# A change to a kernel

A Trainium2 kernel in raw Bass. Each change is traced through the code before it is run; then its result is given, and at the end why.

## The inputs

The reference program's inputs, by name, type and shape:

~~~text
x: float32 [6250, 256]
src: int32 [100000]
dst: int32 [100000]
edge_type_16: int32 [100000]
L0_gnn_relvectors: float32 [16, 256]
L0_gnn_w_ih: float32 [768, 256]
L0_gnn_w_hh: float32 [768, 256]
L0_gnn_b_ih: float32 [768]
L0_gnn_b_hh: float32 [768]
L0_ffn_sW1: float32 [256, 256]
L0_ffn_sb1: float32 [256]
L0_ffn_sW2: float32 [256, 128]
L0_ffn_sb2: float32 [128]
L0_ffn_sW3: float32 [128, 256]
L0_ffn_sb3: float32 [256]
L0_ffn_eW1: float32 [4, 256, 128]
L0_ffn_eb1: float32 [4, 128]
L0_ffn_eW2: float32 [4, 128, 64]
L0_ffn_eb2: float32 [4, 64]
L0_ffn_eW3: float32 [4, 64, 256]
L0_ffn_eb3: float32 [4, 256]
L0_ffn_gW: float32 [256, 4]
L0_ffn_gb: float32 [4]
L1_gnn_W: float32 [256, 256]
L1_gnn_b: float32 [256]
L1_ffn_Wr: float32 [256, 8]
L1_ffn_br: float32 [8]
L1_ffn_ln_g: float32 [8, 256]
L1_ffn_ln_b: float32 [8, 256]
L1_ffn_W1: float32 [8, 256, 1024]
L1_ffn_b1: float32 [8, 1024]
L1_ffn_W2: float32 [8, 1024, 256]
L1_ffn_b2: float32 [8, 256]
~~~

## The kernel

This version passes the check below. Parts that the changes do not touch are left out, as marked.

~~~python
from contextlib import ExitStack
import concourse.bass as bass
from concourse import mybir
F32 = mybir.dt.float32
BF16 = mybir.dt.bfloat16
FR = mybir.dt.float32r
I32 = mybir.dt.int32
ALU = mybir.AluOpType
ACT = mybir.ActivationFunctionType
AX = mybir.AxisListType.X
ds = bass.ds
P = 128
# ... lines 13 to 18 left out
NPAD = NT * P
GW = 4
GROUPS = NT // GW
# ... lines 22 to 28 left out
PASS = BLOCKS + M
# ... lines 30 to 32 left out
BIG = float(1 << 20)
# ... lines 34 to 38 left out
E1 = 8
TT = 256
SUB = TT // P
CAP = NPAD + TT
YB = 4
ECOLS = CAP // P
LCOLS = E1 * ECOLS + SUB
TURN_CREDIT = 3
CREDIT = 1
LOOP = "the loop's bounds and the edge windows keep it inside"
def program(nc, a, out):
    assert NT == GROUPS * GW + 1 and EP * EJ * P >= NE and BLOCKS % M == 0 and PASS % M == 0
    def narrow(value, low, high):
        return nc.s_assert_within(value, low, high, skip_runtime_bounds_check_because=LOOP)
    with ExitStack() as ctx:
# ... lines 54 to 59 left out
        table1 = nc.dram_tensor("table1", (NPAD, PARTS * D), BF16).ap()
        table2 = nc.dram_tensor("table2", (NPAD, PARTS * D), BF16).ap()
        normal = nc.dram_tensor("normal", (NPAD, D), F32).ap()
        results = nc.dram_tensor("results", (2 * NPAD + TT, D), F32).ap()
# ... lines 64 to 74 left out
        lists = sb("lists", [1, 3 * E1 + 1], I32)
        ts_idx = sb("ts_idx", [P, GW, E1], F32)
        def x_cols(first, count):
            return x_res[:, ds(first * D, count * D)]
# ... lines 79 to 97 left out
        def settled(eng):
            eng.sem_inc(waits_passed, 1)
        def halves(w):
            return [(half, 2 * half, min(2, w - 2 * half)) for half in range((w + 1) // 2)]
        class Chain:
            def __init__(self, eng, name, per):
                self.eng, self.sem, self.per = eng, sem(name), per
            def begin(self, round_):
                base = round_ * self.per
                self.base, self.n = base if isinstance(base, int) else self.eng.snap(base), 0
            def link(self, instruction):
                self.n += 1
                instruction.then_inc(self.sem, 1)
                self.eng.wait_ge(self.sem, self.base + self.n)
            def end(self):
                assert self.n <= self.per, self.n
                if self.n < self.per:
                    self.eng.sem_inc(self.sem, self.per - self.n)
# ... lines 116 to 120 left out
        def ln_variance(dve, chain, var_ready, w, w0, stats_, mean_var_):
            settled(dve)
# ... lines 123 to 125 left out
            settled(dve)
# ... lines 127 to 145 left out
        Wr = sb("Wr", [P, C, E1], F32, graph)
        gcnT = sb("gcnT", [P, C, D], F32, graph)
        br = sb("br", [1, E1], F32, graph)
# ... lines 149 to 185 left out
        iw = [sb(f"iw{n}", [P, n_], I32, setup) for n, n_ in enumerate((P, NT, NT * EJ, EJ, GW * E1))]
# ... lines 187 to 213 left out
        def table1_groups(eng, stages):
            with eng.Fori(0, GROUPS // 2) as pair:
# ... lines 216 to 247 left out
        with nc.Block() as block:
            @block.sync
            def _(sp):
                sp.wait_ge(edges_clear, 1)
                full = NE // (EJ * P)
                left = NE - full * EJ * P
                for n, name in enumerate(("dst", "src", "edge_type_16")):
                    e = a[name]
                    sp.dma_start(edge_i[n][0:full, :],
                                 e[0:full * EJ * P].rearrange("(p c) -> p c", p=full)).then_inc(edges_loaded, 16)
                    sp.dma_start(edge_i[n][full:full + 1, 0:left],
                                 e[full * EJ * P:NE].rearrange("(p c) -> p c", p=1)).then_inc(edges_loaded, 16)
                sp.dma_start(x_res[:, 0:(NT - 1) * D].rearrange("p (t d) -> p t d", d=D),
                             a["x"][0:(NT - 1) * P, :].rearrange("(t p) d -> p t d", p=P)).then_inc(x_loaded, 16)
                sp.dma_start(x_res[0:N - (NT - 1) * P, (NT - 1) * D:NT * D],
                             a["x"][(NT - 1) * P:N, :]).then_inc(x_tail_loaded, 16)
                sp.sem_inc(s_left, CREDIT + 1)
                sp.wait_ge(lohi_ready, 2)
                sp.dma_start(free_after[:, :], free_i[0:NT, :]).then_inc(free_stored, 16)
                def store(g, w, buffers):
                    part_ = buffers[5]
                    sp.wait_ge(s_lo, TURN_CREDIT + 2 * g + (2 if w > 1 else 1))
                    sp.dma_start(table1[ds(g * W, w * P), :].rearrange("(t p) d -> p t d", p=P),
                                 part_[:, 0:w, :]).then_inc(s_out, 16)
                    sp.wait_ge(s_out, 16 * g + 16)
                    sp.sem_inc(s_left, 1)
                table1_groups(sp, lambda g, w, buffers: [lambda: store(g, w, buffers)])
                sp.wait_ge(free_stored, 16)
            @block.gpsimd
            def _(pool):
# ... lines 278 to 281 left out
                nc.gpsimd.iota(iw[4][:, :], pattern=[[0, GW], [1, E1]], base=0, channel_multiplier=0).then_inc(iotas, 1)
# ... lines 283 to 295 left out
            def _(act):
                n = 0
                def load(dst, src):
                    nonlocal n
                    n += 1
                    act.dma_start(dst, src, allow_slow_non_contiguous=True).then_inc(loads_done, 16)
# ... lines 302 to 326 left out
                weights["loads"] = n
                def stages(g, w, buffers):
                    _, mean_var_, stdev_, _, h4_, part_, rest_ = buffers
                    def high():
                        for half, lo, k in halves(w):
                            act.wait_ge(s_h, g + 1)
                            act.wait_ge(s_left, g + CREDIT)
# ... lines 334 to 347 left out
                for dst, blocks in ((wihT, 6), (whhT, 6)):
                    for c in range(C):
                        for j0 in range(0, blocks, 4):
# ... lines 351 to 353 left out
                            nc.scalar.activation(dst[0][:, c, j0 * P:(j0 + k) * P], bank[(turned - 1) % 6][:, 0:k * P],
                                                 ACT.Copy).then_inc(raw_high, 1)
                act.wait_ge(consts_ready, 4)
                act.sem_inc(s_mid, TURN_CREDIT)
                act.sem_inc(s_lo, TURN_CREDIT)
# ... lines 359 to 361 left out
            def _(dve):
                chain = Chain(dve, "setup_chain", 96)
                chain.begin(0)
# ... lines 365 to 375 left out
                nc.vector.tensor_copy(ts_idx[:, :, :], iw[4][:, :].rearrange("p (t j) -> p t j", j=E1))
# ... lines 377 to 391 left out
                chain.link(nc.vector.scalar_tensor_tensor(ov2[0:EP], wlow[0:EP], float(P), low, ALU.add, ALU.is_gt))
# ... lines 393 to 399 left out
                for n in range(3):
                    dst = (dstT, srcT, typeT)[n]
                    c0 = 0 if n == 1 else U
                    view = dst[:, c0:c0 + CHUNKS].rearrange("p (k j) -> p j k", j=EJ)
# ... lines 404 to 418 left out
                first, last, seen, bump, nth, top, spare_a, spare_b = (tables[:, k, :] for k in range(8))
# ... lines 420 to 432 left out
                chain.link(nc.vector.scalar_tensor_tensor(spare_b, upto[0:1, 0:NT], float(SPAN), last, ALU.mult, ALU.add))
# ... lines 434 to 439 left out
                chain.link(nc.vector.tensor_tensor(bump, first, seen, ALU.is_lt))
                chain.link(nc.vector.tensor_copy(nth, bump))
                nth = scan(nth, spare_b, ALU.add)
                chain.link(nc.vector.scalar_tensor_tensor(top, nth, float(PASS), last, ALU.mult, ALU.add))
                chain.link(nc.vector.tensor_scalar(top[:, 0:1], top[:, 0:1], 0.0, None, ALU.max))
                top = scan(top, first, ALU.max)
                chain.link(nc.vector.tensor_scalar(last, nth, float(PASS), 1.0, ALU.mult, ALU.subtract))
                chain.link(nc.vector.tensor_tensor(last, last, bump, ALU.mult))
                chain.link(nc.vector.tensor_tensor(top[:, 0:NT - 1], top[:, 0:NT - 1], last[:, 1:NT], ALU.max))
                chain.link(nc.vector.tensor_scalar(top[:, NT - 1:NT], nth[:, NT - 1:NT], float(PASS), float(BLOCKS - 1),
# ... lines 450 to 457 left out
                chain.link(nc.vector.tensor_scalar(last, nth, -float(PASS), 1.0, ALU.mult, ALU.add))
                nc.vector.tensor_tensor(windows[:, 2 * NT + 1:3 * NT], last[:, 1:NT], top[:, 0:NT - 1], ALU.add)
                chain.link(nc.vector.tensor_scalar(early[:, :], windows[:, NT:2 * NT], float(MH), None, ALU.min))
                nc.vector.memset(at_block[0:NT, 1, :], 1.0)
                chain.link(nc.vector.tensor_tensor(nth, nth, bump, ALU.subtract))
                chain.link(nc.vector.scalar_tensor_tensor(bump[:, 1:NT], nth[:, 1:NT], -float(PASS), top[:, 0:NT - 1],
# ... lines 464 to 470 left out
                nc.vector.tensor_scalar(at_block[0:NT, 0, :], upto[0:NT, :], float(M), col[0:NT, 0:1],
# ... lines 472 to 476 left out
                def columns(first):
                    return ident[0:G_ROWS, first:first + E0].unsqueeze(2).to_broadcast([G_ROWS, E0, 64])
# ... lines 479 to 482 left out
                dve.wait_ge(loads_done, 16 * weights["loads"])
# ... lines 484 to 491 left out
                for dst, blocks in ((wihT, 6), (whhT, 6)):
                    for c in range(C):
                        for j0 in range(0, blocks, 4):
# ... lines 495 to 498 left out
                            nc.vector.tensor_tensor(dst[1][:, c, o], bank[(turned - 1) % 6][:, 0:k * P],
                                                    dst[0][:, c, o].bitcast(F32), ALU.subtract).then_inc(raw_copied, 1)
# ... lines 501 to 509 left out
                def stages(g, w, buffers):
                    stats_, mean_var_, stdev_, rstd_, h4_, part_, rest_ = buffers
                    def variance():
                        variance_chain.begin(g)
                        ln_variance(dve, variance_chain, s_var, w, g * GW, stats_, mean_var_)
                    def normalise():
                        rstd_chain.begin(g)
                        ln_rstd_(dve, rstd_chain, s_std, g, w, stdev_, rstd_)
                        nc.vector.tensor_copy(ln_mean[:, ds(g * GW, w)], mean_var_[:, 0:w, 0])
                        nc.vector.tensor_copy(ln_rstd[:, ds(g * GW, w)], rstd_[:, 0:w])
# ... lines 520 to 536 left out
            def _(pe):
# ... lines 538 to 567 left out
                pe.wait_ge(loads_done, 16 * weights["loads"])
# ... lines 569 to 592 left out
        def window_first(eng, t):
            return eng.value_load(windows[0:1, ds(t, 1)], min_val=0, max_val=NT * PASS)
        def ring(eng, n, blocks):
            return narrow(eng.snap((n % blocks) * U), 0, (blocks - 1) * U)
        def pool_chunks(pool, q):
            count = pool.value_load(passes[0:1, 0:1], min_val=1, max_val=NT)
            with pool.Fori(0, count) as p:
                pool.dma_start(frees[:, :], free_after[ds(p, 1), :]).then_inc(q.frees, 16)
                pool.wait_ge(q.frees, p * 16 + 16)
                settled(pool)
                def ready(i, blocks):
                    pool.wait_ge(q.landed[i % M], p * (BLOCKS // M * 16 * U) + (i // M + 1) * (16 * U))
                    pool.sem_inc(q.rows_ready, blocks)
                for i in range(BLOCKS):
                    pool.wait_ge(q.used, pool.value_load(frees[0:1, i:i + 1], min_val=1, max_val=NT * (PASS + 1) + MH))
                    settled(pool)
# ... lines 609 to 613 left out
                    if i > 0:
                        ready(i - 1, 1)
                ready(BLOCKS - 1, 1 + PASS - BLOCKS)
        def dve_onehots(dve, q, t, late):
            if late:
                blocks = dve.value_load(windows[0:1, ds(t + NT, 1)], min_val=1, max_val=PASS + 1)
                with dve.If(blocks > MH):
                    dve_onehots_of(dve, q, t, MH, blocks)
            else:
                dve_onehots_of(dve, q, t, 0, dve.value_load(early[0:1, ds(t, 1)], min_val=1, max_val=MH))
        def dve_onehots_of(dve, q, t, j0, j1):
            before = dve.snap(window_first(dve, t) + t)
            first = dve.value_load(windows[0:1, ds(t + 2 * NT, 1)], min_val=0, max_val=PASS)
            base = tbase[:, ds(t, 1)]
            def block_onehots(j):
                n = dve.snap(before + j)
                k = narrow(dve.snap((first + j) * U), 0, KCOLS - U)
                slot = ring(dve, n, MH)
                dve.wait_ge(q.used, n + 1)
                last = nc.vector.scalar_tensor_tensor(
                    onehot[:, ds(slot, U), :], iota_row[:, :].unsqueeze(1).to_broadcast([P, U, P]), base,
                    dstT[:, ds(k, U)].unsqueeze(2).to_broadcast([P, U, P]), ALU.add, ALU.is_equal)
                if q.with_types:
                    last = nc.vector.tensor_tensor(
                        typehot[:, ds(slot, U), :], iota_row[:, 0:RELS].unsqueeze(1).to_broadcast([P, U, RELS]),
                        typeT[:, ds(k, U)].unsqueeze(2).to_broadcast([P, U, RELS]), ALU.is_equal)
                last.then_inc(q.hot, 1)
            with dve.Fori(j0, j1) as j:
                block_onehots(j)
        def pe_window(pe, q, t, acc):
            first = window_first(pe, t)
            blocks = pe.value_load(windows[0:1, ds(t + NT, 1)], min_val=1, max_val=PASS + 1)
# ... lines 646 to 648 left out
            with pe.Fori(0, blocks) as j:
                m = pe.snap(first + j)
                n = pe.snap(m + t)
                slot, hot_slot = ring(pe, m, M), ring(pe, n, MH)
                row0 = narrow(pe.snap(slot * (PARTS * D)), 0, (M - 1) * U * PARTS * D)
                hot0 = narrow(pe.snap(hot_slot * P), 0, (MH - 1) * U * P)
                type0 = narrow(pe.snap(hot_slot * RELS), 0, (MH - 1) * U * RELS) if q.with_types else None
                pe.wait_ge(q.hot, n + 1)
                pe.wait_ge(q.rows_ready, m + 1)
                for s in range(U):
                    hot = hots[:, ds(hot0 + s * P, P)]
                    for part_ in range(PARTS):
                        last = nc.tensor.matmul(acc[:, 0:D], hot, ring_rows[:, ds(row0 + (s * PARTS + part_) * D, D)],
                                                start=False, stop=False, skip_group_check=True)
                    if q.with_types:
                        last = nc.tensor.matmul(acc[:, D:width], hot, types[:, ds(type0 + s * RELS, RELS)],
# ... lines 665 to 676 left out
        def router_buffers(name, where):
            f = {k: sb(f"{name}_{k}", [P, GW, E1], F32, where) for k in ("lg", "ex", "p", "c", "eq1", "eq2", "p2")}
# ... lines 679 to 726 left out
        def pe_d1(pe, g, w):
# ... lines 728 to 746 left out
            def products(acc, o, terms, begin, end, waits=()):
                steps = [(w_half, m_half, k) for w_, m_ in terms
                         for w_half, m_half in ((w_[0], m_[0]), (w_[1], m_[0]), (w_[0], m_[1])) for k in range(C)]
                for at, (w_half, m_half, k) in enumerate(steps):
# ... lines 751 to 753 left out
                    last = nc.tensor.matmul(acc, w_half[:, k, o:o + P], m_half[:, k, 0:n],
                                            start=begin and at == 0, stop=end and at == len(steps) - 1)
# ... lines 756 to 778 left out
        def turn(g, w, b0, b1, ready, done, pe):
            pe.wait_ge(S[ready], g + 1)
# ... lines 781 to 814 left out
        def pe_d4(pe, g, w):
# ... lines 816 to 826 left out
            def l3(half_of, j, weight, begin, end):
                for half, lo, k in halves(w):
                    for i in range(lo, lo + k):
                        last = nc.tensor.matmul(bank[3 + half][:, (i - lo) * D:(i - lo + 1) * D],
                                                half_of[:, j, i * P:(i + 1) * P], weight, start=begin and i == lo,
# ... lines 832 to 910 left out
        def act_d5(act, g, w):
# ... lines 912 to 916 left out
            for half, lo, k in halves(w):
                act.wait_ge(S["r1_done"], CREDIT + 2 * g + half + 1)
# ... lines 919 to 924 left out
            act.wait_ge(S["lo_done"], CREDIT + 2 * g + 2)
            act.dma_start(table2[ds(first_window(g) * P, w * P), :].rearrange("(t p) d -> p t d", p=P),
                          part[:, 0:w, :]).then_inc(S["table2_out"], 16)
        def normalised(dve, g, w):
            dve.wait_ge(S["hT_ps"], g)
            for i in range(w):
                t = first_window(g) + i
                last = nc.vector.tensor_scalar(h4_in[:, i, :], x_cols(t, 1), ln_mean[:, ds(t, 1)], ln_rstd[:, ds(t, 1)],
# ... lines 933 to 940 left out
        def dve_d1(dve, chain, g, w):
            n = w * P
            chain.begin(g)
# ... lines 944 to 947 left out
            nc.vector.reciprocal(inv_deg[:, ds(first_window(g), w)], deg[:, 0:w])
# ... lines 949 to 964 left out
        def dve_d2(dve, chain, g, w):
# ... lines 966 to 971 left out
            if not (isinstance(g, int) and g == 0):
                dve.wait_ge(S["hi_done"], CREDIT + 2 * g)
            ln_apply(first_window(g), w).then_inc(S["h1_ready"], 1)
        def dve_d3(dve, chain, g, w):
# ... lines 976 to 995 left out
            dve.sem_inc(S["gates_ready"], 1)
# ... lines 997 to 1015 left out
        def dve_d5(dve, chain, g, w):
            if not (isinstance(g, int) and g == GROUPS):
                normalised(dve, g + 1, GW)
            for half, lo, k in halves(w):
                dve.wait_ge(S["hi_done"], CREDIT + 2 * g + half + 1)
                dve.wait_ge(S["lo_done"], CREDIT + 2 * g)
# ... lines 1022 to 1037 left out
        def run_graph(gather, steps, eng):
# ... lines 1039 to 1043 left out
            with eng.Fori(2, GROUPS + 1) as g:
# ... lines 1045 to 1050 left out
        def dve_gather(dve, q, evacuate):
            def gather(g, i):
# ... lines 1053 to 1058 left out
                else:
                    with dve.If(t + 1 < NT):
                        dve_onehots(dve, q, narrow(t + 1, 0, NT - 1), False)
                evacuate(dve, g, i)
            return gather
        with nc.Block() as block:
# ... lines 1065 to 1068 left out
            def _(pe):
                pe.sem_inc(q1.used, MH)
# ... lines 1071 to 1073 left out
            def _(act):
                act.sem_inc(S["hi_done"], CREDIT)
                act.sem_inc(S["lo_done"], CREDIT)
                act.dma_start(spare[:, 0:1], zeros[:, 0:1], allow_slow_non_contiguous=True).then_inc(S["table2_out"], 16)
                run_graph(lambda g, i: None,
                          [lambda g, w, f=f: f(act, g, w) for f in (act_d1, act_d2, act_d3, act_d4, act_d5)], act)
                act.wait_ge(S["table2_out"], 16 * (GROUPS + 2))
            @block.vector
            def _(dve):
                chain = Chain(dve, "layer0_chain", 64)
                dve.sem_inc(S["r1_done"], CREDIT)
                for at in (G_ONE, G_AGAIN + E0):
                    nc.vector.memset(gate_rows[:, :, at:at + 1].bitcast(F32), 1.0)
                normalised(dve, 0, 1)
                run_graph(dve_gather(dve, q1, evacuate1),
                          [lambda g, w, f=f: f(dve, chain, g, w) for f in (dve_d1, dve_d2, dve_d3, dve_d4, dve_d5)], dve)
        layer0.close()
        ffn = ctx.enter_context(ExitStack())
        W1 = sb("W1", [P, C, H], F32, ffn)
        W2 = sb("W2", [P, HC, D], F32, ffn)
        W1_high, W1_low = ([sb(f"W1_{n}0", [P, C, H], FR, ffn)] for n in ("high", "low"))
        W2_high, W2_low = ([sb(f"W2_{n}0", [P, HC, D], FR, ffn)] for n in ("high", "low"))
        b2 = [sb(f"b2_{b}", [P, D], F32, ffn) for b in range(2)]
        b1 = [sb(f"b1_{b}", [P, HC], F32, ffn) for b in range(2)]
        lng = [sb(f"lng_{b}", [P, 2 * C], F32, ffn) for b in range(2)]
        names = ("raw_loaded small_loaded first_raw_loaded first_small_loaded high_ready weights_ready b2_known xs_loaded xs_turned ys_clear rows_known xe_high "
                 "xe_ready g1_ps gelu_done hid_high hid_ready y_ps y_ready y_out expert_done").split()
        X = {n: sem("x_" + n) for n in names}
        SMALL = 4
        def expert_loads(b, e):
            raw = ((W1[:, :, :], a["L1_ffn_W1"][ds(e, 1), :, :].rearrange("a (c p) h -> p (a c) h", p=P)),
                   (W2[:, :, :], a["L1_ffn_W2"][ds(e, 1), :, :].rearrange("a (c p) h -> p (a c) h", p=P)))
            small = ((b1[b][:, :], a["L1_ffn_b1"][ds(e, 1), :].rearrange("a (c p) -> p (a c)", p=P)),
                     (b2[b][:, :], a["L1_ffn_b2"][ds(e, 1), :].to_broadcast([P, D])),
                     (lng[b][:, 0:C], a["L1_ffn_ln_g"][ds(e, 1), :].rearrange("a (c p) -> p (a c)", p=P)),
                     (lng[b][:, C:2 * C], a["L1_ffn_ln_b"][ds(e, 1), :].rearrange("a (c p) -> p (a c)", p=P)))
            assert len(small) == SMALL
# ... lines 1111 to 1121 stand in the diff
            nc.scalar.activation(W2_high[b][:, :, :], W2[:, :, :], ACT.Copy).then_inc(X["high_ready"], 1)
        def dve_split(dve, b, e):
# ... lines 1124 to 1130 stand in the diff
        layer1 = ctx.enter_context(ExitStack())
        rows, onehot, spare, stats, mean_var, stdev, rstd = layer_buffers(1, layer1)
        f1 = router_buffers("f1", layer1)
        xnT = sb("xnT", [P, C, W], F32, layer1)
        sums4 = sb("sums4", [P, GW, D], F32, layer1)
        sumsT = sb("sumsT", [P, C, W], F32, layer1)
        gcn_b = sb("gcn_b", [P, D], F32, layer1)
        filled = sb("filled", [P, NT], F32, layer1)
        chosen = sb("chosen", [P, GW, E1], F32, layer1)
        rank = sb("rank", [P, GW, E1], F32, layer1)
        total = sb("total", [P, GW, E1], F32, layer1)
        region = sb("region", [P, E1], F32, layer1)
        count = sb("count", [P, E1], F32, layer1)
        pos_f = sb("pos_f", [P, GW, 2], F32, layer1)
        pos = sb("pos", [P, 2 * GW], I32, layer1)
        high = sb("high", [P, 2 * GW], I32, layer1)
        high_f = sb("high_f", [P, 2 * GW], F32, layer1)
        low_f = sb("low_f", [P, 2 * GW], F32, layer1)
        place_f = sb("place_f", [P, NT * 2], F32, layer1)
        xn = sb("xn", [P, GW, D], F32, layer1)
        iota_cols = sb("iota_cols", [P, LCOLS], F32, layer1)
        spare_to = sb("spare_to", [P, LCOLS], F32, layer1)
        lowhot = sb("lowhot", [P, 2 * GW, P], F32, layer1)
        highhot = sb("highhot", [P, 2 * GW, LCOLS - SUB], F32, layer1)
        q2 = Gather("g2", table2, False)
        names = ("gcn_b_loaded filled_ready sumsT_ps sumsT_sb gcn_ps var std xn_ready xnT_ps xnT_sb logit_ps lg_ready ex_ready chosen_ready rank_ps "
                 "cols_ready spares_ready xn_out lists_hot listed").split()
        R = {n: sem("r_" + n) for n in names}
        def pe_e0(pe, g, w):
            pe.wait_ge(q2.evacuated, first_window(g) + w)
            for c in range(C):
# ... lines 1162 to 1173 left out
        def pe_e1(pe, g, w):
# ... lines 1175 to 1182 left out
            for i in range(w):
                o = slice(i * E1, (i + 1) * E1)
# ... lines 1185 to 1190 left out
        def pe_e2(pe, g, w):
            flat = chosen[:, 0:w, :].rearrange("p t e -> p (t e)")
            pe.wait_ge(R["chosen_ready"], g + 1)
            nc.tensor.matmul(bank[2][:, W // 4:W // 4 + w * E1], ustrict[:, :], flat, start=True, stop=True)
            nc.tensor.matmul(bank[2][:, W // 2:W // 2 + w * E1], ones[:, :], flat, start=True, stop=True).then_inc(R["rank_ps"], 1)
        def pe_e3(pe, g, w):
            first, last_ = isinstance(g, int) and g == 0, isinstance(g, int) and g == GROUPS
            for k in range(2 * w):
                pe.wait_ge(R["lists_hot"], first_window(g) * 2 + k + 1)
                nc.tensor.matmul(bank[3][:, 0:LCOLS - SUB], lowhot[:, k, :], highhot[:, k, :],
                                 start=first and k == 0, stop=last_ and k == 2 * w - 1,
# ... lines 1202 to 1208 left out
        def act_e1(act, g, w):
# ... lines 1210 to 1214 left out
            act.dma_start(normal[ds(first_window(g) * P, w * P), :].rearrange("(t p) d -> p t d", p=P),
# ... lines 1216 to 1218 left out
        def dve_e1(dve, chain, g, w):
            if isinstance(g, int) and g == 0:
                dve_split(dve, 0, 0)
            chain.begin(g)
# ... lines 1223 to 1225 left out
            for i in range(w):
                t = first_window(g) + i
                last = nc.vector.scalar_tensor_tensor(x_cols(t, 1), gcn_b[:, :], filled[:, ds(t, 1)], x_cols(t, 1),
# ... lines 1229 to 1240 left out
        def dve_e2(dve, chain, g, w):
            dve.wait_ge(R["logit_ps"], g + 1)
            router_logits(f1, chain, bank[2][:, 0:w * E1], w, E1).then_inc(R["lg_ready"], 1)
            dve.wait_ge(R["ex_ready"], g + 1)
            router_choice(f1, chain, w, E1)
# ... lines 1246 to 1248 left out
            wts = row_wt[:, ds(first_window(g) * 2, w * 2)].rearrange("p (t s) -> p t s", s=2)
# ... lines 1250 to 1253 left out
        def dve_e3(dve, chain, g, w):
            eq = [f1[k][:, 0:w, :] for k in ("eq1", "eq2")]
            dve.wait_ge(R["rank_ps"], g + 1)
            nc.vector.tensor_copy(rank[:, 0:w, :], bank[2][:, W // 4:W // 4 + w * E1].rearrange("p (t e) -> p t e", e=E1))
            chain.link(nc.vector.tensor_copy(total[:, 0:w, :], bank[2][:, W // 2:W // 2 + w * E1].rearrange("p (t e) -> p t e", e=E1)))
# ... lines 1259 to 1269 left out
            chain.link(nc.vector.scalar_tensor_tensor(low_f[:, 0:2 * w], high_f[:, 0:2 * w], -float(P), flat,
                                                      ALU.mult, ALU.add))
            if isinstance(g, int) and g == 0:
                dve.wait_ge(R["cols_ready"], 2)
            else:
                dve.wait_ge(R["listed"], first_window(g) * 2)
            for k in range(2 * w):
                nc.vector.tensor_scalar(lowhot[:, k, :], iota_row[:, :], low_f[:, k:k + 1], None, ALU.is_equal)
                nc.vector.tensor_scalar(highhot[:, k, :], iota_cols[:, 0:LCOLS - SUB], high_f[:, k:k + 1],
                                        place_f[:, ds(first_window(g) * 2 + k, 1)], ALU.is_equal,
                                        ALU.mult).then_inc(R["lists_hot"], 1)
            chain.end()
        def evacuate2(dve, g, i):
            t = first_window(g) + i
            acc = BANKS2[i] if not (isinstance(t, int) and t == 0) else BANKS2[GW - 1]
            dve.wait_ge(q2.done, t + 1)
            if not (isinstance(g, int) and g == 0):
                dve.wait_ge(R["sumsT_ps"], g)
            nc.vector.tensor_scalar(sums4[:, i, :], acc[:, 0:D], inv_deg[:, ds(t, 1)], None,
                                    ALU.mult).then_inc(q2.evacuated, 1)
        with nc.Block() as block:
            @block.gpsimd
            def _(pool):
                nc.gpsimd.iota(from_list[:, :], pattern=[[1, LCOLS]], base=0,
                               channel_multiplier=0).then_inc(R["cols_ready"], 1)
                nc.gpsimd.iota(to_list[:, :], pattern=[[0, LCOLS // SUB], [1, SUB]], base=2 * NPAD + 1,
                               channel_multiplier=SUB).then_inc(R["spares_ready"], 1)
                pool_chunks(pool, q2)
            @block.tensor
            def _(pe):
                pe.sem_inc(q2.used, MH)
                steps = [lambda g, w: pe_e0(pe, g, w), lambda g, w: pe_e1(pe, g, w), lambda g, w: pe_e2(pe, g, w), lambda g, w: pe_e3(pe, g, w), nothing]
                run_graph(lambda g, i: pe_windows(pe, q2, g, i, BANKS2), steps, pe)
            @block.scalar
# ... lines 1304 to 1310 stand in the diff
                act.wait_ge(R["xn_out"], 16 * (GROUPS + 1))
            @block.vector
            def _(dve):
                start = Chain(dve, "count_chain", 32)
                start.begin(0)
                nc.vector.tensor_scalar(filled[:, :], inv_deg[:, :], -1.0, 1.0, ALU.mult,
                                        ALU.add).then_inc(R["filled_ready"], 1)
                start.link(nc.vector.tensor_scalar(region[:, :], ts_idx[:, 0, :], float(CAP), None, ALU.mult))
                start.link(nc.vector.tensor_copy(count[:, :], region[:, :]))
                dve.wait_ge(R["cols_ready"], 1)
                dve.wait_ge(R["spares_ready"], 1)
                nc.vector.tensor_copy(iota_cols[:, :], from_list[:, :])
                nc.vector.tensor_copy(place_f[:, :], place[:, :]).then_inc(R["cols_ready"], 1)
                start.link(nc.vector.tensor_copy(spare_to[:, :], to_list[:, :]))
                chain = Chain(dve, "layer1_chain", 64)
                run_graph(dve_gather(dve, q2, evacuate2),
                          [lambda g, w, f=f: f(dve, chain, g, w) for f in (dve_e1, dve_e2, dve_e3)] + [nothing, nothing], dve)
                listed = bank[3][:, 0:LCOLS - SUB]
                all_, empty = slice(0, LCOLS - SUB), slice(LCOLS - SUB, LCOLS)
                dve.wait_ge(R["listed"], 2 * NT)
                nc.vector.tensor_scalar(to_list[:, empty], spare_to[:, empty], 1.0, None, ALU.subtract)
                nc.vector.memset(from_list[:, empty], 0)
                start.link(nc.vector.tensor_scalar(from_list[:, all_], listed, 1.0, 0.0, ALU.subtract, ALU.max))
                nc.vector.tensor_single_scalar(from_list[:, all_], from_list[:, all_], 1, ALU.arith_shift_right)
                start.link(nc.vector.scalar_tensor_tensor(spare_to[:, all_], listed, 0.0, spare_to[:, all_],
                                                          ALU.is_equal, ALU.mult))
                nc.vector.scalar_tensor_tensor(to_list[:, all_], listed, 1.0, spare_to[:, all_],
# ... lines 1338 to 1344 stand in the diff
                    start.link(nc.vector.tensor_tensor(lists[0:1, 2 * E1 + e + 1:2 * E1 + e + 2],
                                                       lists[0:1, 2 * E1 + e:2 * E1 + e + 1],
                                                       lists[0:1, E1 + e:E1 + e + 1], ALU.add))
        layer1.close()
        for halves_, name, shape in ((W1_high, "W1_high1", [P, C, H]), (W1_low, "W1_low1", [P, C, H]),
                                     (W2_high, "W2_high1", [P, HC, D]), (W2_low, "W2_low1", [P, HC, D])):
            halves_.append(sb(name, shape, FR, ffn))
        xs = sb("xs", [P, SUB, D], F32, ffn)
        ys = sb("ys", [P, SUB, D], F32, ffn)
        rows_of, to_new, to_mid, to_old = (sb(name, [P, SUB], I32, ffn) for name in
                                           ("rows_of", "to_new", "to_mid", "to_old"))
        xe = sb("xe", [P, C, TT], F32, ffn)
        xe_high, xe_low = (sb(f"xe_{n}", [P, C, TT], FR, ffn) for n in ("high", "low"))
        hid = sb("hid", [P, HC, TT], F32, ffn)
# ... lines 1359 to 1380 stand in the diff
            else:
                with eng.If(pair < E1 // 2 - 1):
                    step()
# ... lines 1384 to 1397 stand in the diff
                shift = Chain(pool, "to_chain", 3)
                shift.begin(0)
                nc.gpsimd.tensor_copy(to_new[:, :], to_list[:, LCOLS - SUB:LCOLS])
                shift.link(nc.gpsimd.tensor_copy(to_mid[:, :], to_list[:, LCOLS - SUB:LCOLS]))
                shift.end()
                pool.wait_ge(X["ys_clear"], 1)
                def shift_to(n, at):
                    shift.begin(n + 1)
                    pool.wait_ge(X["y_ready"], n * SUB + 1)
                    settled(pool)
                    for newer, older in ((to_mid[:, :], to_old), (to_new[:, :], to_mid), (to_list[:, at], to_new)):
                        shift.link(nc.gpsimd.tensor_copy(older[:, :], newer))
                        settled(pool)
                def load(n, at):
                    pool.wait_ge(X["xs_turned"], n + CREDIT)
                    settled(pool)
                    nc.gpsimd.tensor_copy(rows_of[:, :], from_list[:, at]).then_inc(X["rows_known"], 1)
                    pool.wait_ge(X["rows_known"], n + 1)
                    settled(pool)
                    for s in range(SUB):
                        nc.gpsimd.indirect_dma_start(
                            out=xs[:, s, :], out_offset=None, in_=normal,
                            in_offset=bass.IndirectOffsetOnAxis(rows_of[:, s:s + 1], axis=0)).then_inc(X["xs_loaded"], 16)
                def store(n):
                    for s in range(SUB):
                        pool.wait_ge(X["y_ready"], n * SUB + s + 1)
                        settled(pool)
                        nc.gpsimd.indirect_dma_start(
                            out=results, out_offset=bass.IndirectOffsetOnAxis(to_old[:, s:s + 1], axis=0),
                            in_=ys[:, s, :], in_offset=None).then_inc(X["y_out"], 16)
                def tile(b, e, j, n):
                    at = ds(narrow(pool.snap(e * ECOLS + j * SUB), 0, LCOLS - SUB), SUB)
# ... lines 1430 to 1432 left out
                expert_tiles(pool, tile)
# ... lines 1434 to 1443 left out
            def _(pe):
                def turn_tile(n):
                    pe.wait_ge(X["xs_loaded"], n * (16 * SUB) + 16 * SUB)
                    for c in range(C):
                        for s in range(SUB):
                            o = c * TT + s * P
# ... lines 1450 to 1456 left out
                    nc.tensor.matmul(acc, w_high, m_low, start=False, stop=False)
                    return nc.tensor.matmul(acc, w_low, m_high, start=False, stop=stop)
                def tile(b, e, j, n):
                    pe.wait_ge(X["xe_ready"], n + 1)
                    for hc in range(HC):
                        if hc % 2 == 0:
                            pe.wait_ge(X["gelu_done"], n * HC + hc + 2)
                        o = (hc % 2) * TT
                        for c in range(C):
                            block_ = slice(hc * P, (hc + 1) * P)
                            last = halves_product(bank[1 + hc // 2][:, o:o + TT],
                                                  (W1_high[b][:, c, block_], W1_low[b][:, c, block_]),
                                                  (xe_high[:, c, :], xe_low[:, c, :]), c == 0, c == C - 1)
                        if hc % 2 == 1:
                            last.then_inc(X["g1_ps"], 1)
                    turn_tile(n + 1)
                    pe.wait_ge(X["y_ready"], n * SUB + 2 * SUB)
                    for hc in range(HC):
                        if hc % 2 == 0:
                            pe.wait_ge(X["hid_ready"], n * PAIRS + hc // 2 + 1)
                        for s in range(SUB):
                            tokens = slice(s * P, (s + 1) * P)
                            last = halves_product(bank[5 + s][:, 0:D], (hid_high[:, hc, tokens], hid_low[:, hc, tokens]),
                                                  (W2_high[b][:, hc, :], W2_low[b][:, hc, :]), hc == 0, hc == HC - 1)
                    last.then_inc(X["y_ps"], 1)
                def expert_end(b, e, pair):
                    nc.tensor.matmul(bank[7][:, 0:P], zeros[:, 0:P], zeros[:, 0:P], start=True,
                                     stop=True).then_inc(X["expert_done"], 1)
                for s in range(SUB):
                    last = nc.tensor.matmul(bank[5 + s][:, 0:D], zeros[:, 0:P], zeros[:, 0:D], start=True, stop=True)
                last.then_inc(X["y_ps"], 1)
# ... lines 1488 to 1494 stand in the diff
                def tile(b, e, j, n):
                    for pair in range(PAIRS):
                        act.wait_ge(X["g1_ps"], n * PAIRS + pair + 1)
                        for hc in (2 * pair, 2 * pair + 1):
                            o = (hc % 2) * TT
                            nc.scalar.activation(hid[:, hc, :], bank[1 + pair][:, o:o + TT], ACT.Gelu,
                                                 bias=b1[b][:, hc:hc + 1]).then_inc(X["gelu_done"], 1)
# ... lines 1502 to 1508 stand in the diff
                def results_out(n):
                    dve.wait_ge(X["y_ps"], n + 1)
                    dve.wait_ge(X["y_out"], n * (16 * SUB) + 16 * SUB)
                    dve.wait_ge(X["b2_known"], n + 1)
                    for s in range(SUB):
                        nc.vector.tensor_tensor(ys[:, s, :], bank[5 + s][:, 0:D], b2_of_tile[:, :],
                                                ALU.add).then_inc(X["y_ready"], 1)
                def tile(b, e, j, n):
                    dve.wait_ge(X["xs_turned"], CREDIT + n + 1)
                    for c in range(C):
                        last = nc.vector.tensor_scalar(xe[:, c, :], bank[0][:, c * TT:(c + 1) * TT], lng[b][:, c:c + 1],
                                                       lng[b][:, C + c:C + c + 1], ALU.mult, ALU.add)
                    last.then_inc(X["xe_high"], 1)
                    dve.wait_ge(X["xe_high"], 2 * n + 1)
                    nc.vector.tensor_copy(xe_high[:, :, :], xe[:, :, :]).then_inc(X["xe_high"], 1)
                    dve.wait_ge(X["xe_high"], 2 * n + 2)
                    nc.vector.tensor_tensor(xe_low[:, :, :], xe[:, :, :], xe_high[:, :, :].bitcast(F32),
                                            ALU.subtract).then_inc(X["xe_ready"], 1)
                    results_out(n)
                    dve.wait_ge(X["y_ready"], n * SUB + 2 * SUB)
                    nc.vector.tensor_copy(b2_of_tile[:, :], b2[b][:, :]).then_inc(X["b2_known"], 1)
                    for pair in range(PAIRS):
                        dve.wait_ge(X["hid_high"], n * PAIRS + pair + 1)
                        both = slice(2 * pair, 2 * pair + 2)
                        nc.vector.tensor_tensor(hid_low[:, both, :], hid[:, both, :], hid_high[:, both, :].bitcast(F32),
# ... lines 1534 to 1540 stand in the diff
        ffn.close()
        comb = ctx.enter_context(ExitStack())
        y = [sb(f"y{b}", [P, GW, 2 * D], F32, comb) for b in range(YB)]
        y_landed = [sem(f"y_landed{b}") for b in range(YB)]
        c_half, c_used, c_out = (sem("c_" + n) for n in ("half", "used", "out"))
        def all_groups(eng, body):
            with eng.Fori(0, GROUPS // YB) as round_:
                for b in range(YB):
                    body(round_ * YB + b, b, round_, GW)
            body(GROUPS, 0, GROUPS // YB, 1)
        assert GROUPS % YB == 0
        with nc.Block() as block:
            @block.scalar
            def _(act):
                def load(g, b, pair, w):
                    act.wait_ge(c_used, g * GW + GW)
                    act.dma_start(y[b][:, 0:w, :],
                                  results[ds(g * (2 * W), w * 2 * P), :].rearrange("(t p s) d -> p t (s d)", p=P, s=2)
                                  ).then_inc(y_landed[b], 16)
                all_groups(act, load)
            @block.vector
            def _(dve):
                dve.sem_inc(c_used, YB * GW)
                def group(g, b, pair, w):
                    dve.wait_ge(y_landed[b], pair * 16 + 16)
                    for s in range(2):
                        for i in range(w):
                            t = g * GW + i
                            if s == 1 and i == 0:
                                dve.wait_ge(c_half, g + 1)
                            last = nc.vector.scalar_tensor_tensor(
                                x_cols(t, 1), y[b][:, i, s * D:(s + 1) * D], row_wt[:, ds(t * 2 + s, 1)], x_cols(t, 1),
# ... lines 1573 to 1579 left out
            def _(sp):
                with sp.Fori(0, GROUPS) as g:
                    sp.wait_ge(c_used, g * GW + (YB + 1) * GW)
                    sp.dma_start(out[ds(g * W, W), :].rearrange("(t p) d -> p t d", p=P),
                                 x_cols(g * GW, GW).rearrange("p (t d) -> p t d", d=D)).then_inc(c_out, 16)
                sp.wait_ge(c_used, NT + YB * GW)
                sp.dma_start(out[GROUPS * W:N, :], x_res[0:N - GROUPS * W, (NT - 1) * D:NT * D]).then_inc(c_out, 16)
                sp.wait_ge(c_out, 16 * (GROUPS + 1))
_INS = ["x", "src", "dst", "edge_type_16", "L0_gnn_relvectors", "L0_gnn_w_ih", "L0_gnn_w_hh", "L0_gnn_b_ih",
# ... lines 1589 to 1607 left out
~~~

## The check

Each version is built for the chip and then run in the instruction-level simulator with its race detector on. The run must end, and the outputs must be finite and agree with the reference within bounds. A version can fail by a data race, a semaphore race, a deadlock, NaN or inf, wrong values, a read of memory that it has not written, or a refusal by the build. The simulator fills memory that was never written with NaN and refuses most reads of bytes that still belong to an earlier tile.

## Change 1, to the kernel above

~~~diff
--- before.py
+++ after.py
@@ -1111,11 +1111,16 @@
             return raw, small
         def first_expert(e):
             return "first_" if isinstance(e, int) and e == 0 else ""
-        def load_expert(eng, b, e):
-            raw, small = expert_loads(b, e)
-            for loads, name in ((raw, "raw_loaded"), (small, "small_loaded")):
-                for dst, src in loads:
-                    eng.dma_start(dst, src, allow_slow_non_contiguous=True).then_inc(X[first_expert(e) + name], 16)
+        def load_raw(eng, e):
+            for dst, src in expert_loads(0, e)[0]:
+                eng.dma_start(dst, src, allow_slow_non_contiguous=True).then_inc(X[first_expert(e) + "raw_loaded"], 16)
+        def load_small(eng, b, e):
+            for dst, src in expert_loads(b, e)[1]:
+                eng.dma_start(dst, src, allow_slow_non_contiguous=True).then_inc(X[first_expert(e) + "small_loaded"], 16)
+        def small_loaded(eng, e):
+            eng.wait_ge(X["first_small_loaded"], 16 * SMALL)
+            if not first_expert(e):
+                eng.wait_ge(X["small_loaded"], e * (16 * SMALL))
         def act_split(act, b, e):
             act.wait_ge(X[first_expert(e) + "raw_loaded"], e * 32 if not first_expert(e) else 32)
             nc.scalar.activation(W1_high[b][:, :, :], W1[:, :, :], ACT.Copy).then_inc(X["high_ready"], 1)
@@ -1124,7 +1129,6 @@
             dve.wait_ge(X["high_ready"], e * 2 + 1)
             nc.vector.tensor_tensor(W1_low[b][:, :, :], W1[:, :, :], W1_high[b][:, :, :].bitcast(F32),
                                     ALU.subtract).then_inc(X["weights_ready"], 1)
-            dve.wait_ge(X[first_expert(e) + "small_loaded"], e * (16 * SMALL) if not first_expert(e) else 16 * SMALL)
             dve.wait_ge(X["high_ready"], e * 2 + 2)
             nc.vector.tensor_tensor(W2_low[b][:, :, :], W2[:, :, :], W2_high[b][:, :, :].bitcast(F32),
                                     ALU.subtract).then_inc(X["weights_ready"], 1)
@@ -1304,7 +1308,8 @@
             def _(act):
                 act.dma_start(gcn_b[:, :], a["L1_gnn_b"].rearrange("(j p) -> j p", j=1).to_broadcast([P, D]),
                               allow_slow_non_contiguous=True).then_inc(R["gcn_b_loaded"], 16)
-                load_expert(act, 0, 0)
+                load_raw(act, 0)
+                load_small(act, 0, 0)
                 act_split(act, 0, 0)
                 run_graph(lambda g, i: None, [lambda g, w: act_e0(act, g, w), lambda g, w: act_e1(act, g, w),
                                               nothing, nothing, nothing], act)
@@ -1338,7 +1343,7 @@
                                                ALU.subtract, ALU.add)
                 rows_i, tiles_i = lists[0:1, 0:E1], lists[0:1, E1:2 * E1]
                 start.link(nc.vector.tensor_tensor(rows_i, count[0:1, :], region[0:1, :], ALU.subtract))
-                start.link(nc.vector.tensor_scalar(tiles_i, rows_i, float(TT - 1), float(TT), ALU.add, ALU.max))
+                start.link(nc.vector.tensor_scalar(tiles_i, rows_i, float(TT - 1), float(2 * TT), ALU.add, ALU.max))
                 start.link(nc.vector.tensor_single_scalar(tiles_i, tiles_i, TT.bit_length() - 1, ALU.arith_shift_right))
                 start.link(nc.vector.memset(lists[0:1, 2 * E1:2 * E1 + 1], 0))
                 for e in range(E1):
@@ -1359,22 +1364,33 @@
         hid_high, hid_low = (sb(f"hid_{n}", [P, HC, TT], FR, ffn) for n in ("high", "low"))
         b2_of_tile = sb("b2_of_tile", [P, D], F32, ffn)
         PAIRS = HC // 2
-        def expert_tiles(eng, body, before_expert=None, after_expert=None):
+        def expert_tiles(eng, body, before_expert=None, after_first_tile=None, after_expert=None):
             with eng.Fori(0, E1 // 2) as pair:
                 for b in range(2):
                     e = pair * 2 + b
                     if before_expert:
                         before_expert(b, e, pair)
-                    tiles = eng.value_load(lists[0:1, ds(e + E1, 1)], min_val=1, max_val=NPAD // TT + 1)
+                    tiles = eng.value_load(lists[0:1, ds(e + E1, 1)], min_val=2, max_val=NPAD // TT + 1)
                     first = eng.value_load(lists[0:1, ds(e + 2 * E1, 1)], min_val=0, max_val=E1 * (NPAD // TT + 1))
-                    with eng.Fori(0, tiles) as j:
+                    begin = 0
+                    if after_first_tile:
+                        body(b, e, 0, first)
+                        after_first_tile(b, e, pair)
+                        begin = 1
+                    with eng.Fori(begin, tiles) as j:
                         body(b, e, j, eng.snap(first + j))
                     if after_expert:
                         after_expert(b, e, pair)
         def all_tiles(eng):
-            return eng.value_load(lists[0:1, 3 * E1:3 * E1 + 1], min_val=E1, max_val=E1 * (NPAD // TT + 1))
+            return eng.value_load(lists[0:1, 3 * E1:3 * E1 + 1], min_val=2 * E1, max_val=E1 * (NPAD // TT + 1))
         def weights_ready(eng):
             return lambda b, e, pair: eng.wait_ge(X["weights_ready"], e * 2 + 2)
+        def expert_ready(eng):
+            def ready(b, e, pair):
+                eng.wait_ge(X["weights_ready"], e * 2 + 2)
+                eng.wait_ge(X["first_small_loaded"], 16 * SMALL)
+                eng.wait_ge(X["small_loaded"], e * (16 * SMALL) + CREDIT)
+            return ready
         def unless_last(eng, b, pair, step):
             if b == 0:
                 step()
@@ -1384,14 +1400,20 @@
         with nc.Block() as block:
             @block.sync
             def _(sp):
+                sp.sem_inc(X["small_loaded"], CREDIT)
+                load_raw(sp, 1)
                 with sp.Fori(0, E1 // 2) as pair:
                     for b in range(2):
                         e = pair * 2 + b
+                        sp.wait_ge(X["expert_done"], e + CREDIT)
+                        settled(sp)
+                        unless_last(sp, b, pair, lambda: load_small(sp, 1 - b, narrow(e + 1, 1, E1 - 1)))
                         sp.wait_ge(X["weights_ready"], e * 2 + 2)
                         settled(sp)
-                        sp.wait_ge(X["expert_done"], e + CREDIT)
-                        settled(sp)
-                        unless_last(sp, b, pair, lambda: load_expert(sp, 1 - b, narrow(e + 1, 1, E1 - 1)))
+                        with sp.If(pair < E1 // 2 - 1):
+                            sp.wait_ge(X["weights_ready"], e * 2 + 4)
+                            settled(sp)
+                            load_raw(sp, narrow(e + 2, 2, E1 - 1))
             @block.gpsimd
             def _(pool):
                 nc.gpsimd.memset(ys[:, :, :], 0.0).then_inc(X["ys_clear"], 1)
@@ -1488,7 +1510,7 @@
                 pe.sem_inc(X["xs_turned"], CREDIT)
                 pe.sem_inc(X["expert_done"], CREDIT)
                 turn_tile(0)
-                expert_tiles(pe, tile, weights_ready(pe), expert_end)
+                expert_tiles(pe, tile, weights_ready(pe), None, expert_end)
             @block.scalar
             def _(act):
                 act.sem_inc(X["gelu_done"], HC)
@@ -1502,7 +1524,7 @@
                         act.wait_ge(X["gelu_done"], n * HC + HC + 2 * pair + 2)
                         both = slice(2 * pair, 2 * pair + 2)
                         nc.scalar.activation(hid_high[:, both, :], hid[:, both, :], ACT.Copy).then_inc(X["hid_high"], 1)
-                expert_tiles(act, tile, weights_ready(act), lambda b, e, pair: unless_last(
+                expert_tiles(act, tile, expert_ready(act), lambda b, e, pair: unless_last(
                     act, b, pair, lambda: act_split(act, 1 - b, e + 1)))
             @block.vector
             def _(dve):
@@ -1534,7 +1556,7 @@
                                                 ALU.subtract).then_inc(X["hid_ready"], 1)
                 dve.sem_inc(X["y_ready"], SUB)
                 nc.vector.memset(b2_of_tile[:, :], 0.0).then_inc(X["b2_known"], 1)
-                expert_tiles(dve, tile, weights_ready(dve), lambda b, e, pair: unless_last(
+                expert_tiles(dve, tile, expert_ready(dve), lambda b, e, pair: unless_last(
                     dve, b, pair, lambda: dve_split(dve, 1 - b, e + 1)))
                 n = all_tiles(dve)
                 results_out(n)
~~~

### Trace

1. The diff, hunk by hunk.
- `load_expert` becomes `load_raw` (W1, W2, `raw_loaded`) and `load_small` (b1, b2, lng, `small_loaded`). A helper `small_loaded` appears, with no printed caller.
- `dve_split` loses its wait on `small_loaded`.
- Layer 1's scalar engine calls both loads for expert 0.
- `tiles_i` has a floor of `2 * TT` instead of `TT`.
- `expert_tiles` gains `after_first_tile`, peels tile 0 and loops from `begin`. Minimum counts become 2 and `2 * E1`. `expert_ready` waits on weights and small tensors.
- The sync queue gets a credit on `small_loaded`, an early `load_raw(sp, 1)` and a new order of waits.
- Tensor passes `expert_end` in the fourth hook slot. Scalar and vector use `expert_ready` and split after the first tile.

2. Tile counts. For 0 rows, max(255, 512) >> 8 = 2. For 257 rows, max(512, 512) >> 8 = 2. For 513 rows, 768 >> 8 = 3. So `Fori(1, tiles)` always has a trip. The other engines use the same list from 0 and see the same count. Totals are summed from the same `tiles_i`. An added empty tile reads list columns inside its expert's `ECOLS = CAP // P`, with `CAP = NPAD + TT`, and its scatter goes to the spare rows of `results`. Two empty tiles reuse those rows, but `results_out` waits `y_out` before `ys` is rewritten. This closes.

3. Hook positions. `expert_tiles(pe, tile, weights_ready(pe), None, expert_end)` puts `expert_end` in `after_expert`, and `begin` stays 0. Scalar and vector pass their lambda third, as `after_first_tile`. Tile 0 gets `n = first`; their `tile` bodies do not use j. This closes.

4. Can the earlier split overwrite weights still in use? During expert e, `act_split(act, 1 - b, e + 1)` writes the buffer last used by expert e-1. It follows tile 0 of e, where scalar waited `X["g1_ps"], n * PAIRS + pair + 1`. That increment rides on a tensor matmul of expert e, and the Trainium skill's tensor-engine page says matmuls start and complete in program order, so the W2 products of e-1 are done. Vector's `dve_split` follows `hid_high` waits that derive from those scalar instructions. This closes.

5. Raw weights. At the start sync loads expert 1: `raw_loaded` goes to 32. W1 and W2 were split for expert 0 inside the preceding Block, so this first write rests on the Block boundary, whose mechanism is not printed. The memory of the closed layer 1 is also reused across that boundary. Scalar waits `e * 32` = 32 for expert 1. At e = 0 sync waits `weights_ready` 2, then 4, and only then loads expert 2. At e = 5 it waits 14 and loads expert 7; at e = 6, 7 the `If` is skipped. Seven loads, experts 1 to 7. Each new raw load follows `weights_ready` of the previous expert, whose split waited for the previous raw load. The shared semaphore never has two experts' raw loads in flight. This closes.

6. Is there a cycle? Expert 1's split needs raw 1, issued before the loop. Sync at e = 0 then waits `weights_ready` 4, reached after tile 0 of expert 0, which needs weights 0, `first_small_loaded` and the credit on `small_loaded`. At e = 1 sync needs `expert_done` 2, from expert 0. Expert 1 needs small 1, issued at e = 0. At e = 7, only expert 6's end and weights 16 are needed. No cycle.

7. Small buffers as memory. `load_small(sp, 1 - b, e + 1)` overwrites the buffer of expert e-1. It waits `X["expert_done"], e + CREDIT`, meaning e-1 has ended on tensor. That end needs all `hid_ready` increments, which follow the Gelu reads of b1, the lng reads and the `b2_of_tile` copy on vector. Readers are finished. The readers' own waits are the next question.

8. Small tensors as a semaphore. Values: credit 1, then 64 per expert from 1. `expert_ready` waits `e * (16 * SMALL) + CREDIT`: 1, 65, 129, ... 449 for e = 7. The totals agree. For expert 0, the separate `first_small_loaded` covers the data.
Can the four loads of expert e+1 be in flight while those of e are? Take e = 1. Small 1 is issued at iteration 0 and should carry the count to 65. Sync then waits `weights_ready` 2 and 4. Value 4 comes from `dve_split` of expert 1, and the diff removes from it the line `dve.wait_ge(X[first_expert(e) + "small_loaded"], ...)`. So 4 says nothing of small 1.
Iteration 1 waits `expert_done` 2, that is, the end of expert 0 on tensor. Expert 0 used `first_small_loaded` and the credit only; nothing in it waits for 65. Sync then issues small 2 on the same semaphore.

9. Do the waiters of 65 precede that issue some other way? Scalar and vector reach `expert_ready` of expert 1 after their last tile of expert 0. Tensor's `expert_end` depends on the last `hid_ready`, which vector increments before its wait for 65. No line ahead of that issue makes tensor or sync wait until scalar or vector has passed 65. A hidden order by queue does not help: the Trainium skill's DMA page says completion is not FIFO per issuing engine, and warns that with two DMAs in flight on one semaphore a wait can be filled by the later one's early engine completions.
So 65 can be met by, say, 48 from small 1 plus 16 from small 2, with one tensor of expert 1 not landed. The same holds at 129 against small 3, and so on. Before the change, sync's wait for `weights_ready` 2e+2 ahead of `load_expert` included vector's wait for small e, which closed this gap. Now the wait can be met by different increments.

10. Would timing conceal it? Small 1 is normally long landed when expert 0 ends, so values in the simulator would come out right. A race detector goes by order, and none is shown. The resulting read of b1, b2 or lng before arrival is a consequence of the same fault.

11. Weighing. Tile counts, hooks, weight buffers, raw loads and progress close. The one open fault is `small_loaded`: expert e+1's increments are unordered with the wait for expert e's, first at the wait for 65. The forecast is a semaphore race reported on `small_loaded`; the remaining doubt is whether the detector treats transfers of one queue as ordered.

Verdict before the run: it fails with a semaphore race (chance of passing: 22 in 100).

### Result

The version failed with a semaphore race.

~~~text
SemaphoreRace: SP (I-19161) increments semaphore 194:x_small_loaded from 65 to 81 and is not ordered after Activation (I-22207)'s wait for it >= 65, which can be met by SP (I-19121) (incremented it to 17), SP (I-19126) (incremented it to 33), SP (I-19127) (incremented it to 49), SP (I-19128) (incremented it to 65) and also by SP (I-19126) (incremented it to 33), SP (I-19127) (incremented it to 49), SP (I-19128) (incremented it to 65) and this update: on hardware the wait may pass after either.
~~~

## Why change 1 failed

Another version passed the same check. Against the failing version:

~~~diff
--- before.py
+++ after.py
@@ -1407,12 +1407,12 @@
                         e = pair * 2 + b
                         sp.wait_ge(X["expert_done"], e + CREDIT)
                         settled(sp)
-                        unless_last(sp, b, pair, lambda: load_small(sp, 1 - b, narrow(e + 1, 1, E1 - 1)))
-                        sp.wait_ge(X["weights_ready"], e * 2 + 2)
-                        settled(sp)
-                        with sp.If(pair < E1 // 2 - 1):
+                        def next_small():
                             sp.wait_ge(X["weights_ready"], e * 2 + 4)
                             settled(sp)
+                            load_small(sp, 1 - b, narrow(e + 1, 1, E1 - 1))
+                        unless_last(sp, b, pair, next_small)
+                        with sp.If(pair < E1 // 2 - 1):
                             load_raw(sp, narrow(e + 2, 2, E1 - 1))
             @block.gpsimd
             def _(pool):
~~~

The four `load_small` transfers of each expert from 1 on share `small_loaded`. The credit plus expert 1's four loads give 1 + 4·16 = 65, the value that `expert_ready` awaits at e = 1. At iteration 1 SP issues expert 2's loads after `sp.wait_ge(X["expert_done"], e + CREDIT)`, which only proves that expert 0 ended; its earlier wait for `weights_ready` 4 follows a split that runs during expert 0. Neither follows Activation's wait for 65, nor the completion of expert 1's small loads. So I-19161's 65 to 81 is ordered after neither that wait nor the increments it counts, and one late load of expert 1 can be replaced by one of expert 2.

Before the change, `dve_split` waited for expert e's small loads before `weights_ready` reached 2e+2, and SP waited for that ahead of the next load.

The repair puts `sp.wait_ge(X["weights_ready"], e * 2 + 4)` ahead of `load_small` inside `next_small`. That count needs expert e+1's split on both engines: vector waits for scalar's `high_ready`, and each engine splits after passing `expert_ready` for e. This cures the order.

The deciding rule is in the message, and the Trainium skill's DMA page supports it: DMAs sharing a semaphore can fill an earlier wait. On a chip a stale b1, b2 or lng could be read if an expert 1 load is that late; not run.

The trace in hindsight. The forecast was right, by the right cause. Steps 8 and 9 decided it: the removed vector wait, the `expert_done` value of 2 that proves only expert 0's end, and the sum 1 + 48 + 16 = 65. The result settles the doubt left in step 11: transfers issued by one SP queue are not taken as completing in issue order, since the message names I-19126 to I-19128 plus I-19161 as a second way to reach 65. Step 5 leans on the unprinted mechanism of the Block boundary, and step 10's remark that values would come out right is a guess, not run. The trace named no second fault.

To carry over. When a change moves or deletes a wait on a semaphore that successive DMA batches share, check that the issuer of the next batch still waits, directly or through another engine, for the previous batch's full count, or for something every waiter of the previous count does after passing its wait.
